# A change to a kernel

A Trainium2 kernel in raw Bass. Each change is traced through the code before it is run; then its result is given, and at the end why.

## The inputs

From the reference program:

~~~python
kernel_name = 'mk_xattn_ffn_d1_seqx_r4_3b887f'
~~~

The reference program's inputs, by name, type and shape:

~~~text
x: float32 [8, 512, 256]
ctx_1024: float32 [8, 1024, 256]
mask_BxS2_bf1: bool [8, 1024]
L0_xattn_Wq: float32 [1024, 256]
L0_xattn_Wkv: float32 [2048, 256]
L0_xattn_Wout: float32 [256, 1024]
L0_xattn_b_out: float32 [256]
L0_ffn_ln1_g: float32 [256]
L0_ffn_ln1_b: float32 [256]
L0_ffn_w1: float32 [1024, 256]
L0_ffn_b1: float32 [1024]
L0_ffn_ln2_g: float32 [1024]
L0_ffn_ln2_b: float32 [1024]
L0_ffn_w2: float32 [256, 1024]
L0_ffn_b2: float32 [256]
~~~

## The kernel

This version passes the check below. Parts that the changes do not touch are left out, as marked.

~~~python
from contextlib import ExitStack
import concourse.bass as bass
from concourse import mybir
ALU = mybir.AluOpType
ACT = mybir.ActivationFunctionType
F32 = mybir.dt.float32
F32R = mybir.dt.float32r
BF16 = mybir.dt.bfloat16
U8 = mybir.dt.uint8
P = 128
B, NQ, NKV, D = 8, 512, 1024, 256
HEADS, DH = 16, 64
QT = NQ // P
DC = D // P
QUAD = 4
PAIR = QUAD // 2
QUADS = HEADS // QUAD
STEPS = B * QUADS
SLOTS = QUAD * QT
KC = NKV // P
NH = NKV // 512
HID = 1024
HC = HID // P
EPS = 1e-5
MASKED = 3e38
LARGEST = 3.4e38
# ... lines 27 to 41 stand in the diff
HALVES = 2
CHUNKS = D // DH
KEYS = 256
TOKENS = NQ // HALVES
def step(at):
    return QUADS * at[0] + at[1]
def valid(at, dn):
    return not isinstance(at[0], int) or 0 <= step(at) + dn < STEPS
def wait(eng, sem, i, per, off):
    if isinstance(i, int) and per * i + off <= 0:
        return
    assert isinstance(i, int) or per + off > 0
    eng.wait_ge(sem, per * i + off)
def wait_batch(eng, sem, at, per, off):
    wait(eng, sem, at[0], per, off)
def wait_step(eng, sem, at, per, off):
    wait(eng, sem, at[0], per * QUADS, per * at[1] + off)
# ... lines 59 to 65 stand in the diff
    eng.sem_inc(passed, 1)
def at_lag(s, lag):
    x = (s - lag) % SLOTS
    return (s - lag) // SLOTS, x // QT, x % QT
def run_loop(eng, body):
    body((-1, QUADS - 1))
    for q in range(QUADS):
        body((0, q))
    with eng.Fori(1, B - 1) as b:
        for q in range(QUADS):
            body((b, q))
    for q in range(QUADS):
        body((B - 1, q))
    body((B, 0))
class Weights:
    def __init__(self, sb):
        self.t1, self.t2 = sb("t1", [P, DC, HID], F32R), sb("t2", [P, HC, D], F32R)
# ... lines 83 to 85 left out
def first_stage(nc, x, b_out, w1T, w2T, b1, n2, b2, weights, xnT, y, b1_kept):
    with ExitStack() as ctx:
        sb = lambda name, shape, dt=F32: ctx.enter_context(nc.sbuf_tensor(name, shape, dt))
        sem = lambda name: ctx.enter_context(nc.semaphore(name))
        rows, xn, yrow = sb("n_rows", [P, QT, D]), sb("n_xn", [P, QT, D]), sb("n_y", [P, QT, D])
        xnt = sb("n_xnt", [P, DC, NQ])
# ... lines 92 to 95 left out
        w1_raw, w2_raw = sb("w1_raw", [P, DC * HID]), sb("w2_raw", [P, HC * D])
# ... lines 97 to 101 left out
        ps = ctx.enter_context(nc.psum_tensor("n_ps", [P, DC, NQ], F32))
        sum_ps = ctx.enter_context(nc.psum_tensor("sum_ps", [P, 512], F32))
        n2_ps = ctx.enter_context(nc.psum_tensor("n2_ps", [P, 512], F32))
        loaded, bias_in, const, ident0 = sem("n_loaded"), sem("n_bias_in"), sem("n_const"), sem("n_ident0")
# ... lines 106 to 110 left out
        with nc.Block() as block:
            @block.sync
            def _(sp):
                sp.dma_start(rows[:], x[0].rearrange("(t p) d -> p t d", p=P)).then_inc(loaded, 16)
# ... lines 115 to 117 left out
                for dst, src in ((b1_raw, b1), (b2_row, b2)):
                    sp.dma_start(dst[:], src.unsqueeze(0).partition_broadcast(dst.shape[0])).then_inc(vec_in, 16)
# ... lines 120 to 122 left out
                for t in range(HALVES):
                    for h in range(HALVES):
                        first = 0 if h == t else DC
                        sp.dma_start(xnT[0, t, :, first:first + DC],
# ... lines 127 to 147 left out
            def _(pe):
# ... lines 149 to 154 left out
                for c in range(DC):
                    for t in range(QT):
                        last = pe.transpose(ps[:, c, t * P:(t + 1) * P], xn[:, t, c * P:(c + 1) * P], ident[:])
# ... lines 158 to 165 left out
            def _(act):
                for w, src, dst in ((1, w2_raw, below), (0, w1_raw, above)):
                    act.wait_ge(w_in[w], 16)
                    act.activation(dst[:], src[:], ACT.Abs, accum_out=abs_part[:, w:w + 1]).then_inc(absed, 1)
                act.wait_ge(const, 2)
                act.wait_ge(vec_in, 48)
                for c in range(HC):
                    last = act.activation(n2_cols[:, c], ones[:], ACT.Copy, scale=n2_sb[:, c:c + 1])
                last.then_inc(n2_ready, 1)
                act.wait_ge(turned, 1)
                act.activation(xnt[:], ps[:], ACT.Copy).then_inc(copied, 1)
            @block.vector
            def _(dve):
                dve.wait_ge(loaded, 16)
# ... lines 180 to 189 left out
                for t in range(QT):
                    last = dve.tensor_scalar(xn[:, t], rows[:, t], mv[:, t, 0:1], rstd[:, t:t + 1],
                                             ALU.subtract, ALU.mult)
# ... lines 193 to 199 left out
                then(dve.tensor_scalar(w_mean[:], sum_ps[:, 0:2], 1.0 / (HID * D), 1e-5, ALU.mult, ALU.max))
                then(dve.reciprocal(w_scale[:], w_mean[:]))
                then(dve.reciprocal(w_mean[:], w_scale[:]))
                for w, src, t in ((1, w2_raw, weights.t2), (0, w1_raw, weights.t1)):
                    scale = w_scale[:, w:w + 1]
                    then(dve.tensor_scalar(above[:], src[:], scale, 0.5, ALU.mult, ALU.is_gt))
                    then(dve.tensor_scalar(below[:], src[:], scale, -0.5, ALU.mult, ALU.is_lt))
                    dve.tensor_tensor(t[:].rearrange("p c n -> p (c n)"), above[:], below[:], ALU.subtract)\
# ... lines 208 to 210 left out
                then(dve.tensor_scalar(b1_scaled[:], b1_raw[:], w_scale[0:2, 0:1], None, ALU.mult))
                then(dve.tensor_copy(b1_hi[:], b1_scaled[:]))
                then(dve.tensor_tensor(b1_parts[:], b1_scaled[:], b1_hi[:].bitcast(F32), ALU.subtract))
# ... lines 214 to 216 left out
                dve.scalar_tensor_tensor(weights.shift_row[:], n2_ps[:, 0:D], w_mean[:, 1:2], b2_row[:],
                                         ALU.mult, ALU.add)
def attention_stage(nc, x, b_out, ctxT, mask, wq, wk, wv, wo, xnT, y):
    with ExitStack() as ctx:
        sb = lambda name, shape, dt=F32: ctx.enter_context(nc.sbuf_tensor(name, shape, dt))
        sem = lambda name: ctx.enter_context(nc.semaphore(name))
        raw_w, raw_in = sb("raw_w", [P, 2, 512]), sb("raw_in", [P, RAW, 512])
        ctx_hi, ctx_lo = (sb(f"ctx_{x}", [P, KC // HALVES, CHUNKS, P], F32R) for x in ("hi", "lo"))
        xn_hi, xn_lo = (sb(f"xn_{x}", [P, CHUNKS, TOKENS], F32R) for x in ("hi", "lo"))
        wq_hi, wq_lo = (sb(f"wq_{x}", [P, CHUNKS, QUAD * DH], F32R) for x in ("hi", "lo"))
        wk_hi, wk_lo = (sb(f"wk_{x}", [P, CHUNKS, QUAD * DH], F32R) for x in ("hi", "lo"))
        wv_hi, wv_lo = (sb(f"wv_{x}", [P, CHUNKS, QUAD * DH], F32R) for x in ("hi", "lo"))
        wo_hi, wo_lo = (sb(f"wo_{x}", [P, PAIR, D], F32R) for x in ("hi", "lo"))
        q_hi, q_lo = (sb(f"q_{x}", [P, PAIR, 2, NQ], F32R) for x in ("hi", "lo"))
        k_hi, k_lo = (sb(f"k_{x}", [P, QUAD, 512], F32R) for x in ("hi", "lo"))
# ... lines 232 to 234 left out
        unit_raw = sb("unit_raw", [P, 2, 512])
        u_half, u_raw = sb("u_half", [P, NQ]), sb("u_raw", [P, PAIR, NQ])
        u_hi, u_lo = (sb(f"u_{x}", [P, PAIR, NQ], F32R) for x in ("hi", "lo"))
# ... lines 238 to 240 left out
        low = sb("low", [P, SLOTS])
# ... lines 242 to 244 left out
        rowsum, rinv = sb("rowsum", [P, SLOTS]), sb("rinv", [P, SLOTS])
        ident = sb("ident", [P, P])
        s_ps = ctx.enter_context(nc.psum_tensor("s_ps", [P, 2, NH, 512], F32))
        t_ps = ctx.enter_context(nc.psum_tensor("t_ps", [P, 2, NQ], F32))
        m_ps = ctx.enter_context(nc.psum_tensor("m_ps", [P, HALVES, 512], F32))
        ident0, ident_ready = sem("ident0"), sem("ident_ready")
        bout_in, half_set, x_in = sem("bout_in"), sem("half_set"), sem("x_in")
        x_stat, x_aggr, x_vared, x_rstded = sem("x_stat"), sem("x_aggr"), sem("x_vared"), sem("x_rstded")
        x_normed, y_added = sem("x_normed"), sem("y_added")
        tile_stored = sem("tile_stored")
# ... lines 255 to 260 stand in the diff
        done = {k: sem(f"done_{k}") for k in PER_QUAD}
        freed = {k: sem(f"freed_{k}") for k in "kq"}
        o_copied, o_half = sem("o_copied"), sem("o_half")
        u_summed = sem("u_summed")
        scored, masked, exped = sem("scored"), sem("masked"), sem("exped")
        inverted, normed = sem("inverted"), sem("normed")
        turned, taken = sem("turned"), [sem("taken_act"), sem("taken_dve")]
        pv = sem("pv")
# ... lines 269 to 272 left out
        passed_dve, passed_pool, passed_sp = sem("passed_dve"), sem("passed_pool"), sem("passed_sp")
        passed_pe = sem("passed_pe")
        def unit_to_evacuate(s):
            if (s - 1) % SLOTS not in UNITS:
                return None
            kind, dn, m = UNITS[(s - 1) % SLOTS]
            return kind, dn + (s - 1) // SLOTS, m
# ... lines 280 to 285 left out
        block = ctx.enter_context(nc.Block())
        @block.sync
        def _(sp):
            def of_batch(b):
                return bass.ds(b, 1) if not isinstance(b, int) else slice(b, b + 1)
            def load_weights(at, kind, dn):
                if not valid(at, dn):
                    return
                if kind == "wq":
                    wait_step(sp, split["wv"], at, 2, 2 * dn)
                elif kind == "wk":
                    wait_step(sp, split["wo"], at, 2, 2 * dn - 2)
                elif kind == "wv":
                    wait_step(sp, split["wq"], at, 2, 2 * dn + 2)
                else:
                    if valid(at, 1):
                        wait_step(sp, split["wk"], at, 2, 4)
                    else:
                        wait_step(sp, split["wo"], at, 2, 0)
                w = {"wq": wq, "wk": wk, "wv": wv, "wo": wo}[kind]
                sp.dma_start(raw_w[:, WEIGHTS.index(kind) % 2], w[turn(at, dn)]).then_inc(loaded[kind], 16)
            def double_weights(at, kind):
                if not valid(at, 1):
                    return
                hi, lo = {"wq": (wq_hi, wq_lo), "wk": (wk_hi, wk_lo), "wv": (wv_hi, wv_lo)}[kind]
                wait_step(sp, split[kind], at, 2, 4)
                for w in (hi, lo):
                    for t in range(HALVES):
                        own, other = slice(t * DH, (t + 1) * DH), slice((1 - t) * DH, (2 - t) * DH)
                        if kind != "wk":
                            sp.dma_start(w[own, DC:CHUNKS].bitcast(F32), w[other, 0:DC].bitcast(F32))\
                                .then_inc(doubled[kind], 16)
                        else:
                            to = w[own, DC:CHUNKS].rearrange("p c (a h d) -> p c a h d", a=PAIR, h=2)
                            src = w[other, 0:DC].rearrange("p c (a h d) -> p c a h d", a=PAIR, h=2)
                            for h in range(2):
                                for c in range(DC):
# ... lines 323 to 336 stand in the diff
                stand_alone(sp, passed_sp)
                if kind == "ctx":
                    sp.dma_start(dst, ctxT[of_batch(b), :, m].rearrange("o p n -> p (o n)")).then_inc(piece_in[kind, m], 16)
                else:
                    src = xnT[of_batch(b), :, :, DC * m:DC * (m + 1)]
                    sp.dma_start(dst.rearrange("p (c n) -> p c n", c=DC), src.rearrange("o t p c n -> (o t p) c n"))\
                        .then_inc(piece_in[kind, m], 16)
            def load_tile(at):
                if valid(at, 1):
                    wait_step(sp, x_normed, at, 1, 1)
                    wait_step(sp, y_added, at, 1, 1)
                    stand_alone(sp, passed_sp)
                    n = (step(at) + X_AHEAD) % STEPS
                    rows = x.rearrange("b (t p) d -> (b t) p d", p=P)
                    src = rows[n:n + 1] if isinstance(n, int) else rows[bass.ds(n, 1)]
                    sp.dma_start(x_row[:], src.rearrange("o p d -> p (o d)")).then_inc(x_in, 16)
            def store_tile_of_y(at):
                if valid(at, 1):
                    b, t = at[0] + (at[1] + X_AHEAD) // QT, (at[1] + X_AHEAD) % QT
                    wait_step(sp, y_added, at, 1, 2)
                    stand_alone(sp, passed_sp)
                    sp.dma_start(y[of_batch(b), :, t].rearrange("o p d -> p (o d)"), y_row[:]).then_inc(tile_stored, 16)
            def store_tile_of_xn(at):
                if valid(at, 1):
                    b, tile = at[0] + (at[1] + X_AHEAD) // QT, (at[1] + X_AHEAD) % QT
                    t, cols = tile // HALVES, slice(tile % HALVES * P, (tile % HALVES + 1) * P)
                    wait_step(sp, done["x"], at, 1, 2)
                    stand_alone(sp, passed_sp)
                    for h in range(HALVES):
                        first = 0 if h == t else DC
                        sp.dma_start(xnT[of_batch(b), t, :, first:first + DC, cols].rearrange("o p c q -> p (o c) q"),
                                     x_t[h * DH:(h + 1) * DH].rearrange("p (c q) -> p c q", c=DC)).then_inc(tile_stored, 16)
            def double_queries(at, dn, m):
                if not valid(at, dn):
                    return
                wait_step(sp, done["q"], at, PAIR, PAIR * dn + m + 1)
# ... lines 373 to 376 left out
            def body(at):
                b, q = at
                for kind, m in TILES_IN[:RAW]:
                    load_tile_in(at, kind, m)
                load_weights(at, "wq", 1)
                load_tile(at)
                if q == 1:
                    if not (isinstance(b, int) and b == 0):
                        wait_step(sp, done["o"], at, 2, -2)
                        stand_alone(sp, passed_sp)
                        sp.dma_start(y[of_batch(b - 1)].rearrange("o p t d -> p (o t) d"), y_sb[:]).then_inc(y_stored, 16)
                        wait_batch(sp, y_stored, at, 16, 0)
                        stand_alone(sp, passed_sp)
                    sp.dma_start(y_sb[:], y[of_batch(b)].rearrange("o p t d -> p (o t) d")).then_inc(y_loaded, 16)
                if q == QUADS - 1 and valid(at, 1):
                    wait_batch(sp, bias_ready, at, 2, 2)
                    stand_alone(sp, passed_sp)
                    sp.dma_start(mask_raw[:], mask[b + 1:b + 2, :].partition_broadcast(P) if isinstance(b, int)
                                 else mask[bass.ds(b + 1, 1), :].partition_broadcast(P)).then_inc(mask_loaded, 16)
                load_weights(at, "wk", 1)
                if valid(at, 0):
                    double_queries(at, 0, 1)
                double_weights(at, "wq")
                for kind, m in TILES_IN[RAW:2 * RAW]:
                    load_tile_in(at, kind, m)
# ... lines 402 to 411 stand in the diff
            run_loop(sp, body)
            sp.wait_ge(done["o"], 2 * STEPS)
            sp.dma_start(y[B - 1], y_sb[:]).then_inc(y_stored, 16)
            sp.wait_ge(y_stored, 16 * B)
            sp.wait_ge(tile_stored, 16 * 3 * STEPS)
        def operands(job):
# ... lines 418 to 435 stand in the diff
            pool.wait_ge(ident0, 1)
            pool.affine_select(out=ident[:], in_=ident[:], compare_op=ALU.not_equal, fill=1.0, base=0,
                               pattern=[[-1, P]], channel_multiplier=1).then_inc(ident_ready, 1)
            pool.memset(half[:], -0.5).then_inc(half_set, 1)
            pool.wait_ge(half_set, 1)
            def before_split(at, kind, dn, m):
                if kind == "us":
                    wait_step(pool, u_ready, at, QUAD, QUAD * dn + 2 * (m + 1))
                    wait_step(pool, u_half_ready, at, QUAD, QUAD * dn + 2 * (m + 1))
# ... lines 445 to 476 stand in the diff
                        stand_alone(pool, passed_pool)
                        pool.tensor_scalar(mask_bias[:, 0], mask_raw[:], -MASKED, MASKED, ALU.mult,
                                           ALU.add).then_inc(bias_ready, 1)
                    if s == 2 and q == 0 and valid(at, 0):
                        wait_step(pool, masked, at, SLOTS, 0)
                        stand_alone(pool, passed_pool)
                        pool.tensor_scalar(mask_bias[:, 1], mask_raw[:], -MASKED, MASKED, ALU.mult,
                                           ALU.add).then_inc(bias_ready, 1)
                    dn, g, j = at_lag(s, 1)
                    if valid(at, dn):
                        t = QT * g + j
                        wait_step(pool, inverted, at, SLOTS, SLOTS * dn + t + 1)
                        tile = probs[:, t % (2 * QT)]
                        stand_alone(pool, passed_pool)
                        pool.tensor_scalar(tile, tile, rinv[:, t:t + 1], 1.0, ALU.mult, ALU.mult).then_inc(normed, 1)
                    todo = unit_to_evacuate(s)
                    if todo and todo[0] in "kq" and valid(at, todo[1]):
                        kind, dn, m = todo
                        wait_step(pool, unit_hi[kind], at, PER_QUAD[kind], PER_QUAD[kind] * dn + m + 1)
# ... lines 496 to 501 stand in the diff
                    if s == X_ADD and valid(at, 1):
                        if is_first(at):
                            pool.wait_ge(bout_in, 16)
                        wait_step(pool, tile_stored, at, 16 * 3, 16 * 3)
                        pool.tensor_tensor(y_row[:], x_row[:], bout[:], ALU.add).then_inc(y_added, 1)
            run_loop(pool, body)
        @block.tensor
        def _(pe):
            def in_halves(hi, lo, at_hi, at_lo, out, rows_in, rows_with, start, stop):
                for w, v in ((hi, at_hi), (hi, at_lo), (lo, at_hi)):
                    first, final = start and w is hi and v is at_hi, stop and w is lo
# ... lines 513 to 516 left out
            def project(kind, m):
                if kind == "k":
                    pair, sub = m // 2, m % 2
                    for c in range(CHUNKS):
                        last = in_halves(wk_hi, wk_lo, ctx_hi, ctx_lo,
                                         lambda t: m_ps[:, t, 0:KEYS].rearrange("p (a k) -> p a k", a=2),
                                         lambda w: w[:, c, pair * P:(pair + 1) * P],
                                         lambda v: v[:, 2 * sub:2 * sub + 2, c], c == 0, c == CHUNKS - 1)
                elif kind == "q":
                    for c in range(CHUNKS):
                        last = in_halves(wq_hi, wq_lo, xn_hi, xn_lo, lambda t: m_ps[:, t, 0:TOKENS],
                                         lambda w: w[:, c, m * P:(m + 1) * P], lambda v: v[:, c],
                                         c == 0, c == CHUNKS - 1)
                elif kind == "v":
                    for c in range(CHUNKS):
                        last = in_halves(ctx_hi, ctx_lo, wv_hi, wv_lo, lambda t: m_ps[:, t, 0:D],
                                         lambda w: w[:, m, c], lambda v: v[:, c], c == 0, c == CHUNKS - 1)
# ... lines 534 to 540 left out
            def transpose_slot(at, dn, g, j):
                for h in range(2):
                    wait_step(pe, taken[h], at, SLOTS, SLOTS * dn + QT * g + j)
                if j == 0:
                    wait_step(pe, normed, at, SLOTS, SLOTS * dn + QT * (g + 1))
                stand_alone(pe, passed_pe)
# ... lines 547 to 555 left out
            def score(at, s):
                g, j = s // QT, s % QT
                wait_step(pe, exped, at, SLOTS, s - 1)
                if j == 0:
                    if g % 2 == 0:
                        wait_step(pe, q_copied[g // 2], at, 64, 64)
                        wait_step(pe, done["k"], at, 4, g + 2)
# ... lines 563 to 570 left out
            def values(at, dn, g, turns):
                if g == 0:
                    wait_step(pe, done["v"], at, 4, 4 * dn + 4)
                if not turns:
                    for r in range(2):
                        wait_step(pe, taken[r], at, SLOTS, SLOTS * dn + QT * (g + 1))
                now = v_sb[:, turn(at, dn) % 2]
                for j in range(QT):
                    for r in range(2):
                        out = m_ps[r * DH:(r + 1) * DH, 0].rearrange("p (t h q) -> p t h q", t=QT, h=2)
                        chunk = pt[:, j, :, r * (NQ // 2):(r + 1) * (NQ // 2)].rearrange("p h (t q) -> p t h q", t=QT)
                        last = pe.matmul(out, now[:, g, 2 * j + r], chunk, start=j == 0, stop=j == QT - 1)
                    last.then_inc(pv, 1)
            def ready(at, kind, dn, m):
                if kind == "k":
                    if m == 0:
# ... lines 587 to 601 stand in the diff
            def taken_before(at, s):
                for back in range(1, SLOTS):
                    dn, slot = (s - back) // SLOTS, (s - back) % SLOTS
                    if slot == X_UNIT and valid(at, dn + 1):
                        wait_step(pe, done["x"], at, 1, dn + 2)
                    if at_lag(slot, PV_LAG)[2] == QT - 1 and valid(at, dn + at_lag(slot, PV_LAG)[0]):
                        for taken_half in (u_half_ready, u_ready):
                            wait_step(pe, taken_half, at, QUAD,
                                      QUAD * (dn + at_lag(slot, PV_LAG)[0]) + at_lag(slot, PV_LAG)[1] + 1)
                        return
                    if slot in UNITS and valid(at, dn + UNITS[slot][1]):
                        kind, ahead, m = UNITS[slot]
                        for gone in {"v": (done["v"],), "o": (o_copied, o_half)}.get(kind) or (freed[kind],):
                            wait_step(pe, gone, at, PER_QUAD[kind], PER_QUAD[kind] * (dn + ahead) + m + 1)
                        return
            def body(at):
                for s in range(SLOTS):
# ... lines 619 to 625 left out
                    if s in UNITS and valid(at, UNITS[s][1]):
# ... lines 627 to 629 left out
                        project(kind, m).then_inc(unit[kind], 1)
                    if jv == QT - 1:
                        taken_before(at, s)
                    if s == X_UNIT and valid(at, 1):
                        wait_step(pe, x_normed, at, 1, 2)
                        for c in range(DC):
                            last = pe.transpose(m_ps[:, 1, c * P:(c + 1) * P], x_n[:, c * P:(c + 1) * P], ident[:])
                        last.then_inc(unit["x"], 1)
# ... lines 638 to 642 left out
        def _(act):
            def evacuate(at, s, kind, dn, m):
                n = PER_QUAD[kind] * dn + m
                wait_step(act, unit[kind], at, PER_QUAD[kind], n + 1)
                if kind == "v":
                    if m == 0:
                        wait_step(act, pv, at, SLOTS, SLOTS * (dn - 1))
                    chunks = v_sb[:, turn(at, dn) % 2, :, m::KC // HALVES].rearrange("p g t d -> p t g d")
                    act.activation(chunks, m_ps[:, :, 0:D].rearrange("p t (g d) -> p t g d", g=QUAD), ACT.Copy)\
                        .then_inc(done["v"], 1)
                    return
                place = RING.index(UNITS[(s - 1) % SLOTS])
                kind0, ahead, m0 = RING[place - 2]
                ahead += (s - 1) // SLOTS - (1 if place < 2 else 0)
                if valid(at, ahead):
                    wait_step(act, done[kind0], at, PER_QUAD[kind0], PER_QUAD[kind0] * ahead + m0 + 1)
                if kind == "o":
                    act.activation(unit_raw[:, place % 2], m_ps[:, 1], ACT.Copy).then_inc(o_copied, 1)
                else:
                    act.activation(halves(unit_raw[:, place % 2]), m_ps[:, :, 0:KEYS], ACT.Copy,
                                   scale=1.0 if kind == "k" else -DH ** -0.5).then_inc(freed[kind], 1)
            def round_unit(at, s, kind, dn, m):
# ... lines 665 to 670 stand in the diff
                act.activation(pt[:, j, 0], t_ps[:, 0], ACT.Copy).then_inc(taken[0], 1)
            def body(at):
                for s in range(SLOTS):
                    du, gu, ju = at_lag(s, U_LAG)
                    if s == X_UNIT + 1 and valid(at, 1):
                        wait_step(act, unit["x"], at, 1, 2)
                        wait_step(act, tile_stored, at, 16 * 3, 16 * 3)
                        act.activation(x_t[:], m_ps[:, 1, 0:D], ACT.Copy).then_inc(done["x"], 1)
                    if ju == QT - 1 and valid(at, du):
                        wait_step(act, pv, at, SLOTS, SLOTS * du + QT * (gu + 1))
                        wait_step(act, u_summed, at, PAIR, PAIR * du + gu // 2)
                        own, other = (slice(0, DH), slice(DH, P)) if gu % 2 == 0 else (slice(DH, P), slice(0, DH))
                        act.activation(u_half[own], m_ps[other, 0], ACT.Copy).then_inc(u_half_ready, 1)
# ... lines 684 to 689 left out
                        take_chunk(at, dt, gt, jt)
                    de, ge, je = at_lag(s, 1)
                    if valid(at, de):
                        t = QT * ge + je
                        wait_step(act, masked, at, SLOTS, SLOTS * de + t + 1)
                        if je == 0:
                            wait_step(act, turned, at, SLOTS, SLOTS * de + QT * (ge - 1))
                        act.activation(probs[:, t % (2 * QT)], s_ps[:, t % 2], ACT.Exp, bias=low[:, t:t + 1],
# ... lines 698 to 703 stand in the diff
        @block.vector
        def _(dve):
            def add_output(at, s, dn, m, half):
                n = PER_QUAD["o"] * dn + m
                dst = y_sb[:, 2 * m:2 * m + 2].rearrange("p t d -> p (t d)")
                if half == 0:
                    wait_step(dve, unit["o"], at, 2, n + 1)
                    if m == 0:
                        wait_batch(dve, y_loaded, at, 16, 16 * ((at[1] + dn) // QUADS + 1))
                    dve.tensor_tensor(dst, m_ps[:, 0], dst, ALU.add).then_inc(o_half, 1)
                else:
                    wait_step(dve, o_half, at, 2, n + 1)
                    wait_step(dve, o_copied, at, 2, n + 1)
                    dve.tensor_tensor(dst, unit_raw[:, RING.index(UNITS[(s - 1) % SLOTS]) % 2], dst, ALU.add)\
                        .then_inc(done["o"], 1)
            def take_chunk(at, dn, g, j):
                wait_step(dve, turned, at, SLOTS, SLOTS * dn + QT * g + j + 1)
                wait_step(dve, pv, at, SLOTS, SLOTS * dn + QT * g + j - 3)
                dve.tensor_copy(pt[:, j, 1], t_ps[:, 1]).then_inc(taken[1], 1)
            def body(at):
                for s in range(SLOTS):
                    for kind, dn, m in JOBS.get(s, []) if is_first(at) else ():
                        if has_job(at, kind, dn):
                            src, hi, lo = operands((kind, dn, m))
                            wait_split(dve, at, kind, dn, 2 * m + 1)
                            dve.tensor_tensor(lo, src, hi.bitcast(F32), ALU.subtract).then_inc(split[kind], 1)
                    du, gu, ju = at_lag(s, U_LAG)
                    if ju == QT - 1 and valid(at, du):
                        own = slice(0, DH) if gu % 2 == 0 else slice(DH, P)
                        wait_split(dve, at, "us", du - 1, 2 * (gu // 2 + 1))
                        wait_step(dve, pv, at, SLOTS, SLOTS * du + QT * (gu + 1))
# ... lines 735 to 742 left out
                    if valid(at, 0):
                        wait_step(dve, scored, at, SLOTS, s + 1)
                        if s == 0 and at[1] % 2 == 0:
                            wait_batch(dve, bias_ready, at, 2, 1 + at[1] // 2)
                        stand_alone(dve, passed_dve)
                        tile = s_ps[:, s % 2]
                        bias = mask_bias[:, at[1] // 2].rearrange("p (h k) -> p h k", h=NH)
                        dve.tensor_tensor_reduce(out=tile, in0=tile, in1=bias, scale=1.0, scalar=LARGEST,
                                                 op0=ALU.add, op1=ALU.min,
                                                 accum_out=low[:, s:s + 1]).then_inc(masked, 1)
                    de, ge, je = at_lag(s, 1)
                    if valid(at, de):
# ... lines 755 to 760 stand in the diff
                        add_output(at, s, *todo[1:], 1)
                    if s == X_STATS and valid(at, 1):
                        wait_step(dve, x_in, at, 16, 32)
                        dve.bn_stats(x_stats[:], x_row[:]).then_inc(x_stat, 1)
                    if s == X_MEAN and valid(at, 1):
                        wait_step(dve, x_stat, at, 1, 2)
                        stand_alone(dve, passed_dve)
                        dve.bn_aggr(x_mv[:], x_stats[:]).then_inc(x_aggr, 1)
# ... lines 769 to 771 left out
                    if s == X_NORM and valid(at, 1):
                        wait_step(dve, unit["x"], at, 1, 1)
                        wait_step(dve, x_rstded, at, 1, 2)
                        dve.tensor_scalar(x_n[:], x_row[:], x_mv[:, 0:1], x_rstd[:, 0:1],
                                          ALU.subtract, ALU.mult).then_inc(x_normed, 1)
# ... lines 777 to 782 left out
def feedforward_stage(nc, g1, n1, g2, weights, b1_kept, y, out):
    with ExitStack() as ctx:
        sb = lambda name, shape, dt=F32: ctx.enter_context(nc.sbuf_tensor(name, shape, dt))
        sem = lambda name: ctx.enter_context(nc.semaphore(name))
        t1, t2, shift_row = weights.t1, weights.t2, weights.shift_row
        ident, half = sb("ident_f", [P, P]), sb("half_f", [P, QT])
        g1_sb, n1_sb, g2_row = sb("g1_sb", [P, DC]), sb("n1_sb", [P, DC]), sb("g2_row", [P, HID])
        y_in, yb = sb("y_in", [P, 2, QT, D]), sb("yb", [P, 2, QT, D])
        z, hn, ht = sb("z", [P, 2, D]), sb("hn", [P, 2, D]), sb("ht", [P, 2, DC, P])
        ht_hi, ht_lo = sb("ht_hi", [P, 2, DC, P], F32R), sb("ht_lo", [P, 2, DC, P], F32R)
# ... lines 793 to 799 left out
        f_ps = ctx.enter_context(nc.psum_tensor("f_ps", [P, 2, HID], F32))
        g_ps = ctx.enter_context(nc.psum_tensor("g_ps", [P, HC, P], F32))
        h_ps = ctx.enter_context(nc.psum_tensor("h_ps", [P, 512], F32))
        o_ps = ctx.enter_context(nc.psum_tensor("o_ps", [P, 512], F32))
# ... lines 804 to 818 left out
        def loop(eng, body):
            body(-1)
            body(0)
            with eng.Fori(1, PAIRS - 1) as i:
# ... lines 823 to 825 left out
        block = ctx.enter_context(nc.Block())
        @block.sync
        def _(sp):
            for u in range(2):
                sp.sem_inc(out_stored[u], 16)
            def body(i):
                for n in (1, 2):
                    b = 2 * i + n
                    if not isinstance(i, int) or 0 <= b < B:
                        wait(sp, z_ready, i, TILES, QT * (n - 1))
                        wait(sp, yb_ready, i, TILES, QT * (n - 1))
                        src = y[b:b + 1] if isinstance(i, int) else y[bass.ds(b, 1)]
                        sp.dma_start(y_in[:, n % 2], src.rearrange("o p t d -> p (o t) d")).then_inc(y_in_s[n % 2], 16)
# ... lines 839 to 846 left out
            for dst, src in ((g1_sb, g1), (n1_sb, n1), (g2_row, g2.unsqueeze(0).partition_broadcast(P))):
                sp.dma_start(dst[:], src).then_inc(vec_in, 16)
# ... lines 849 to 857 left out
        def _(pool):
# ... lines 859 to 864 left out
            def body(i):
                for s in range(TILES):
                    if tile_ok(i, s, NORM_LAG):
# ... lines 868 to 873 left out
                        pool.tensor_tensor(gm[:, r], gn[:, r], g2_row[:], ALU.mult).then_inc(gm_ready, 1)
# ... lines 875 to 877 left out
                    if tile_ok(i, s, -PARTS_LEAD):
                        x = s + PARTS_LEAD
                        wait(pool, h_hi, i, TILES, x + 1)
                        pool.tensor_tensor(ht_lo[:, x % 2], ht[:, x % 2], ht_hi[:, x % 2].bitcast(F32),
                                           ALU.subtract).then_inc(h_lo, 1)
# ... lines 883 to 890 left out
        def _(pe):
            pe.wait_ge(const, 2)
            pe.wait_ge(b1_in, 16)
            def body(i):
                for s in range(TILES):
# ... lines 896 to 902 left out
                    if tile_ok(i, s, -H_LEAD):
# ... lines 904 to 906 left out
                        for c in range(DC):
                            last = pe.transpose(h_ps[:, c * P:(c + 1) * P], hn[:, x % 2, c * P:(c + 1) * P], ident[:])
                        last.then_inc(h_turned, 1)
                    if tile_ok(i, s, 0):
                        wait(pe, h_lo, i, TILES, s + 1)
                        wait(pe, gelued, i, TILES, s - 1)
                        for c in range(DC):
# ... lines 914 to 932 left out
        def _(act):
            def body(i):
                for s in range(TILES):
# ... lines 936 to 942 left out
                    if tile_ok(i, s, TURN_LAG):
# ... lines 944 to 947 left out
                        act.activation(gt_hi[:, r], g_ps[:], ACT.Copy).then_inc(g_hi, 1)
                    if tile_ok(i, s, -H_LEAD):
# ... lines 950 to 954 left out
                        for c in range(DC):
# ... lines 956 to 965 left out
        def _(dve):
            dve.memset(mv[:], 1.0).then_inc(mv_set, 1)
            dve.wait_ge(mv_set, 1)
            def normalize(dst, rows, s, kind):
                q = (s - 1) % 2
                return dve.tensor_scalar(dst, rows, mv[:, q, kind, 0:1], rstd[:, q, kind:kind + 1],
                                         ALU.subtract, ALU.mult)
            def body(i):
                for s in range(TILES):
                    q = s % 2
                    if tile_ok(i, s, OUT_LAG):
# ... lines 977 to 982 left out
                        dve.scalar_tensor_tensor(out_sb[:, u, t], o_ps[:, 0:D], weights.scale[:, 1:2], yb[:, u, t],
                                                 ALU.mult, ALU.add).then_inc(out_ready, 1)
# ... lines 985 to 999 left out
                    if stats_ok(i, s):
# ... lines 1001 to 1015 left out
                        stand_alone(dve, passed)
# ... lines 1017 to 1025 left out
                    if tile_ok(i, s, TURN_LAG):
                        r = (s - TURN_LAG) % 2
                        wait(dve, g_hi, i, TILES, s - TURN_LAG + 1)
                        dve.tensor_tensor(gt_lo[:, r], g_ps[:], gt_hi[:, r].bitcast(F32),
                                          ALU.subtract).then_inc(g_lo, 1)
                    if tile_ok(i, s, STATS_LAG):
                        r = (s - STATS_LAG) % 2
                        wait(dve, rstded, i, TILES, stats_done(s))
                        dve.scalar_tensor_tensor(gbias[:, r:r + 1], mv[:, q, 0, 0:1], -1.0, rstd[:, q, 0:1],
                                                 ALU.mult, ALU.mult).then_inc(gbiased, 1)
            loop(dve, body)
def build(nc, x, ctxT, mask, wq, wk, wv, wo, b_out, g1, n1, w1T, b1, g2, n2, w2T, b2, out):
    xnT = nc.dram_tensor("xn_scratch", (B + 1, HALVES, DH, CHUNKS, TOKENS), F32, kind="Internal").ap()
    b1_kept = nc.dram_tensor("b1_scratch", (2, HID), F32, kind="Internal").ap()
    y = nc.dram_tensor("y_scratch", (B + 1, P, QT, D), F32, kind="Internal").ap()
    with ExitStack() as ctx:
        weights = Weights(lambda name, shape, dt=F32: ctx.enter_context(nc.sbuf_tensor(name, shape, dt)))
        first_stage(nc, x, b_out, w1T, w2T, b1, n2, b2, weights, xnT, y, b1_kept)
        attention_stage(nc, x, b_out, ctxT, mask, wq, wk, wv, wo, xnT, y)
        feedforward_stage(nc, g1, n1, g2, weights, b1_kept, y, out)
def lay_out(inputs):
    import numpy as np
    get = {k: np.asarray(v) for k, v in inputs.items()}
    inner = HEADS * DH
    cols = QUAD * DH
    def quads(w):
        return np.ascontiguousarray(w.reshape(QUADS, cols, DC, P).transpose(0, 3, 2, 1)).reshape(QUADS, P, DC * cols)
    def swapped_above(w):
        heads = quads(w).reshape(QUADS, HALVES, DH, DC, PAIR, 2, DH).copy()
        heads[:, 1] = heads[:, 1, :, :, :, ::-1]
        return heads.reshape(QUADS, P, DC * cols)
# ... lines 1057 to 1059 left out
    wkv = get["L0_xattn_Wkv"]
    return {
        "x": get["x"],
        "ctxT": own_first(get["ctx_1024"].reshape(B, HALVES, KC // HALVES, P, DC, HALVES, DH))
                  .transpose(0, 1, 5, 2, 4, 3).reshape(B, P, KC // HALVES, CHUNKS * P),
        "mask": get["mask_BxS2_bf1"],
        "wq": quads(get["L0_xattn_Wq"]),
        "wk": swapped_above(wkv[:inner]),
        "wv": quads(wkv[inner:]),
        "wo": np.ascontiguousarray(get["L0_xattn_Wout"].reshape(D, QUADS, PAIR, 2 * DH).transpose(1, 3, 2, 0))
                .reshape(QUADS, P, PAIR * D),
        "b_out": get["L0_xattn_b_out"],
        "g1": np.ascontiguousarray(get["L0_ffn_ln1_g"].reshape(DC, P).T),
        "n1": np.ascontiguousarray(get["L0_ffn_ln1_b"].reshape(DC, P).T),
        "w1T": np.ascontiguousarray(get["L0_ffn_w1"].reshape(HID, DC, P).transpose(2, 1, 0)).reshape(P, DC * HID),
        "b1": get["L0_ffn_b1"],
        "g2": get["L0_ffn_ln2_g"],
        "n2": np.ascontiguousarray(get["L0_ffn_ln2_b"].reshape(HC, P).T),
        "w2T": np.ascontiguousarray(get["L0_ffn_w2"].reshape(D, HC, P).transpose(2, 1, 0)).reshape(P, HC * D),
        "b2": get["L0_ffn_b2"],
# ... lines 1080 to 1094 left out
~~~

## The check

Each version is built for the chip and then run in the instruction-level simulator with its race detector on. The run must end, and the outputs must be finite and agree with the reference within bounds. A version can fail by a data race, a semaphore race, a deadlock, NaN or inf, wrong values, a read of memory that it has not written, or a refusal by the build. The simulator fills memory that was never written with NaN and refuses most reads of bytes that still belong to an earlier tile.

## Change 1, to the kernel above

~~~diff
--- before.py
+++ after.py
@@ -27,15 +27,16 @@
 T_LAG, PV_LAG, U_LAG = 6, 7, 8
 X_STATS, X_MEAN, X_VAR, X_ADD, X_NORM = 0, 1, 3, 4, 4
 UNITS = {0: ("v", 0, 1), 1: ("q", 0, 1), 3: ("k", 0, 2), 4: ("k", 0, 3), 5: ("v", 0, 2), 7: ("v", 0, 3),
-         8: ("q", 1, 0), 9: ("o", -1, 0), 11: ("k", 1, 0), 12: ("o", -1, 1), 13: ("k", 1, 1), 15: ("v", 1, 0)}
+         8: ("q", 1, 0), 9: ("k", 1, 0), 11: ("o", -1, 0), 12: ("o", -1, 1), 13: ("k", 1, 1), 15: ("v", 1, 0)}
 X_UNIT = 6
 RING = [UNITS[s] for s in range(SLOTS) if s in UNITS and UNITS[s][0] != "v"]
 PER_QUAD = {"k": 4, "q": 2, "v": 4, "o": 2, "x": 1}
 X_AHEAD = QT + 1
-JOBS = {0: [("us", -1, 0)], 2: [("wq", 1, 0)], 3: [("xn", 1, 0)], 4: [("xn", 1, 1)], 5: [("wk", 1, 0)],
-        8: [("us", -1, 1)], 9: [("ctx", 1, 0)], 10: [("ctx", 1, 1), ("wv", 1, 0)], 11: [("ctx", 1, 2)],
-        12: [("ctx", 1, 3)], 15: [("wo", 0, 0)]}
-PIECES = {"wo": 1, "wk": 1, "ctx": 4, "wq": 1, "xn": 2, "wv": 1, "us": 2}
+JOBS = {0: [("us", -1, 0)], 2: [("wq", 1, 0)], 5: [("wk", 1, 0)], 8: [("us", -1, 1)], 10: [("wv", 1, 0)],
+        15: [("wo", 0, 0)]}
+TILE_SPLITS = {2: [("xn", 0), ("xn", 1)], 6: [("ctx", 0), ("ctx", 1)], 10: [("ctx", 2), ("ctx", 3)]}
+PIECES = {"wo": 1, "wk": 1, "wq": 1, "wv": 1, "us": 2}
+TILES_OF = {"xn": 2, "ctx": 4}
 WEIGHTS = ("wq", "wk", "wv", "wo")
 TILES_IN = [("xn", 0), ("xn", 1), ("ctx", 0), ("ctx", 1), ("ctx", 2), ("ctx", 3)]
 RAW = 2
@@ -59,7 +60,9 @@
 def turn(at, dn):
     return (at[1] + dn) % QUADS
 def has_job(at, kind, dn):
-    return valid(at, dn) and (kind not in ("xn", "ctx") or turn(at, dn) == 0)
+    return valid(at, dn)
+def takes_tiles(at):
+    return at[1] == QUADS - 1 and valid(at, 1)
 def is_first(at):
     return isinstance(at[0], int) and at[0] < 0
 def stand_alone(eng, passed):
@@ -255,6 +258,8 @@
         loaded = {w: sem(f"loaded_{w}") for w in WEIGHTS}
         piece_in = {(kind, m): sem(f"in_{kind}{m}") for kind, m in TILES_IN}
         split = {k: sem(f"split_{k}") for k in PIECES}
+        tile_hi = {k: sem(f"tile_hi_{k}") for k in TILES_OF}
+        tile_split = {k: sem(f"tile_split_{k}") for k in TILES_OF}
         doubled = {w: sem(f"doubled_{w}") for w in ("wq", "wk", "wv")}
         unit = {k: sem(f"unit_{k}") for k in PER_QUAD}
         unit_hi = {k: sem(f"unit_hi_{k}") for k in "kq"}
@@ -323,14 +328,13 @@
                                     sp.dma_start(to[:, c, :, h].bitcast(F32), src[:, c, :, 1 - h].bitcast(F32))\
                                         .then_inc(doubled[kind], 16)
             def load_tile_in(at, kind, m):
-                if not has_job(at, kind, 1):
+                if not takes_tiles(at):
                     return
                 b, p = at[0] + 1, TILES_IN.index((kind, m))
                 user = (p - RAW) % len(TILES_IN)
                 before, m0 = TILES_IN[user]
-                count = 2 * (m0 + 1)
-                wait_batch(sp, split[before], at, 2 * PIECES[before],
-                           count + (2 * PIECES[before] if p >= RAW else 0))
+                wait_batch(sp, tile_split[before], at, TILES_OF[before],
+                           m0 + 1 + (TILES_OF[before] if p >= RAW else 0))
                 dst = raw_in[:, p % RAW]
                 if kind == "xn" and m == 0:
                     wait_step(sp, tile_stored, at, 16 * 3, 16 * 3)
@@ -402,10 +406,10 @@
                 load_weights(at, "wv", 1)
                 double_weights(at, "wk")
                 store_tile_of_y(at)
+                for kind, m in TILES_IN[2 * RAW:]:
+                    load_tile_in(at, kind, m)
                 store_tile_of_xn(at)
                 double_queries(at, 1, 0)
-                for kind, m in TILES_IN[2 * RAW:]:
-                    load_tile_in(at, kind, m)
                 load_weights(at, "wo", 0)
                 double_weights(at, "wv")
             sp.dma_start(bout[:], b_out.unsqueeze(0).partition_broadcast(P)).then_inc(bout_in, 16)
@@ -418,18 +422,17 @@
             kind, _, m = job
             if kind == "us":
                 return u_raw[:, m], u_hi[:, m], u_lo[:, m]
-            if kind in ("ctx", "xn"):
-                src = raw_in[:, TILES_IN.index((kind, m)) % RAW]
-                if kind == "ctx":
-                    return src.rearrange("p (c n) -> p c n", c=CHUNKS), ctx_hi[:, m], ctx_lo[:, m]
-                return src.rearrange("p (c n) -> p c n", c=DC), xn_hi[:, DC * m:DC * (m + 1)], xn_lo[:, DC * m:DC * (m + 1)]
             hi, lo = {"wq": (wq_hi, wq_lo), "wk": (wk_hi, wk_lo), "wv": (wv_hi, wv_lo), "wo": (wo_hi, wo_lo)}[kind]
             return raw_w[:, WEIGHTS.index(kind) % 2].rearrange("p (c n) -> p c n", c=DC), hi[:, 0:DC], lo[:, 0:DC]
+        def tile_operands(kind, m):
+            src = raw_in[:, TILES_IN.index((kind, m)) % RAW]
+            if kind == "ctx":
+                return src.rearrange("p (c n) -> p c n", c=CHUNKS), ctx_hi[:, m], ctx_lo[:, m]
+            return src.rearrange("p (c n) -> p c n", c=DC), xn_hi[:, DC * m:DC * (m + 1)], xn_lo[:, DC * m:DC * (m + 1)]
         def wait_split(eng, at, kind, dn, count):
-            if kind in ("ctx", "xn"):
-                wait_batch(eng, split[kind], at, 2 * PIECES[kind], count + 2 * PIECES[kind] * ((at[1] + dn) // QUADS))
-            else:
-                wait_step(eng, split[kind], at, 2 * PIECES[kind], count + 2 * PIECES[kind] * dn)
+            wait_step(eng, split[kind], at, 2 * PIECES[kind], count + 2 * PIECES[kind] * dn)
+        def wait_tiles(eng, at, kind, dn, count):
+            wait_batch(eng, tile_split[kind], at, TILES_OF[kind], count + TILES_OF[kind] * ((at[1] + dn) // QUADS))
         @block.gpsimd
         def _(pool):
             pool.memset(ident[:], 0.0).then_inc(ident0, 1)
@@ -445,32 +448,18 @@
                     pool.tensor_tensor(u_raw[:, m], u_raw[:, m], u_half[:], ALU.add).then_inc(u_summed, 1)
                     wait_step(pool, u_summed, at, PAIR, PAIR * dn + m + 1)
                     return
-                if kind in ("ctx", "xn"):
-                    wait_batch(pool, piece_in[kind, m], at, 16, 16 * ((at[1] + dn) // QUADS + 1))
-                else:
-                    wait_step(pool, loaded[kind], at, 16, 16 * (dn + 1))
+                wait_step(pool, loaded[kind], at, 16, 16 * (dn + 1))
                 if kind == "wo":
                     wait_step(pool, unit["o"], at, 2, 2 * dn)
-                if kind == "wk" or (kind == "ctx" and m == 0):
+                if kind == "wk":
                     wait_step(pool, unit["k"], at, 4, 4 * dn)
-                if kind == "wq" or (kind == "xn" and m == 0):
+                if kind == "wq":
                     wait_step(pool, unit["q"], at, 2, 2 * dn)
-                if kind == "wv" or (kind == "ctx" and m == 0):
+                if kind == "wv":
                     wait_step(pool, unit["v"], at, 4, 4 * dn)
             def body(at):
                 b, q = at
                 for s in range(SLOTS):
-                    jobs = [j for j in JOBS.get(s, []) if has_job(at, j[0], j[1])]
-                    for kind, dn, m in jobs:
-                        before_split(at, kind, dn, m)
-                        src, hi, lo = operands((kind, dn, m))
-                        if is_first(at):
-                            wait_split(pool, at, kind, dn, 2 * m)
-                        stand_alone(pool, passed_pool)
-                        pool.tensor_scalar(hi, src, 1.0, 1.0, ALU.mult, ALU.mult).then_inc(split[kind], 1)
-                        if not is_first(at):
-                            wait_split(pool, at, kind, dn, 2 * m + 1)
-                            pool.tensor_tensor(lo, src, hi.bitcast(F32), ALU.subtract).then_inc(split[kind], 1)
                     if s == 12 and q == QUADS - 1 and valid(at, 1):
                         wait_batch(pool, mask_loaded, at, 16, 32)
                         wait_step(pool, masked, at, SLOTS, 0)
@@ -496,6 +485,17 @@
                         pool.tensor_tensor(halves(part(kind, m, k_lo, q_lo)), halves(unit_raw[:, RING.index(UNITS[(s - 1) % SLOTS]) % 2]),
                                            halves(part(kind, m, k_hi, q_hi)).bitcast(F32), ALU.subtract)\
                             .then_inc(done[kind], 1)
+                    jobs = [j for j in JOBS.get(s, []) if has_job(at, j[0], j[1])]
+                    for kind, dn, m in jobs:
+                        before_split(at, kind, dn, m)
+                        src, hi, lo = operands((kind, dn, m))
+                        if is_first(at):
+                            wait_split(pool, at, kind, dn, 2 * m)
+                        stand_alone(pool, passed_pool)
+                        pool.tensor_scalar(hi, src, 1.0, 1.0, ALU.mult, ALU.mult).then_inc(split[kind], 1)
+                        if not is_first(at):
+                            wait_split(pool, at, kind, dn, 2 * m + 1)
+                            pool.tensor_tensor(lo, src, hi.bitcast(F32), ALU.subtract).then_inc(split[kind], 1)
                     if s == X_VAR and valid(at, 1):
                         wait_step(pool, x_vared, at, 1, 2)
                         pool.tensor_tensor(x_rstd[:], x_var[:], half[:], ALU.pow).then_inc(x_rstded, 1)
@@ -587,15 +587,15 @@
                         wait_split(pe, at, "wk", dn, 2)
                         wait_step(pe, doubled["wk"], at, 256, 256 * dn + 256)
                     if m < 2:
-                        wait_split(pe, at, "ctx", dn, 4 * (m + 1))
+                        wait_tiles(pe, at, "ctx", dn, 2 * (m + 1))
                 elif kind == "q" and m == 0:
                     wait_split(pe, at, "wq", dn, 2)
                     wait_step(pe, doubled["wq"], at, 64, 64 * dn + 64)
-                    wait_split(pe, at, "xn", dn, 4)
+                    wait_tiles(pe, at, "xn", dn, 2)
                 elif kind == "v" and m == 0:
                     wait_split(pe, at, "wv", dn, 2)
                     wait_step(pe, doubled["wv"], at, 64, 64 * dn + 64)
-                    wait_split(pe, at, "ctx", dn, 2)
+                    wait_tiles(pe, at, "ctx", dn, 1)
                 elif kind == "o" and m == 0:
                     wait_split(pe, at, "wo", dn, 2)
                     wait_split(pe, at, "us", dn, 4)
@@ -665,6 +665,15 @@
                 wait_step(act, freed[kind], at, PER_QUAD[kind], PER_QUAD[kind] * dn + m + 1)
                 act.activation(part(kind, m, k_hi, q_hi), halves(unit_raw[:, RING.index(UNITS[(s - 1) % SLOTS]) % 2]),
                                ACT.Copy).then_inc(unit_hi[kind], 1)
+            def round_tile(at, kind, m):
+                wait_batch(act, piece_in[kind, m], at, 16, 32)
+                if kind == "xn":
+                    wait_step(act, unit["q"], at, 2, 2)
+                else:
+                    wait_step(act, unit["k"], at, 4, 4 if m >= DC else 3)
+                    wait_step(act, unit["v"], at, 4, m + 1)
+                src, hi, lo = tile_operands(kind, m)
+                act.activation(hi, src, ACT.Copy).then_inc(tile_hi[kind], 1)
             def take_chunk(at, dn, g, j):
                 wait_step(act, turned, at, SLOTS, SLOTS * dn + QT * g + j + 1)
                 wait_step(act, pv, at, SLOTS, SLOTS * dn + QT * g + j - 3)
@@ -698,6 +707,8 @@
                                        scale=-1.0, accum_out=rowsum[:, t:t + 1]).then_inc(exped, 1)
                     if todo and todo[0] in "kq" and valid(at, todo[1]):
                         round_unit(at, s, *todo)
+                    for kind, m in TILE_SPLITS.get(s, []) if takes_tiles(at) else ():
+                        round_tile(at, kind, m)
                     if burst and valid(at, dt):
                         take_chunk(at, dt, gt, jt)
             run_loop(act, body)
@@ -755,6 +766,10 @@
                         t = QT * ge + je
                         wait_step(dve, exped, at, SLOTS, SLOTS * de + t + 1)
                         dve.reciprocal(rinv[:, t:t + 1], rowsum[:, t:t + 1]).then_inc(inverted, 1)
+                    for kind, m in TILE_SPLITS.get(s, []) if takes_tiles(at) else ():
+                        src, hi, lo = tile_operands(kind, m)
+                        wait_batch(dve, tile_hi[kind], at, TILES_OF[kind], TILES_OF[kind] + m + 1)
+                        dve.tensor_tensor(lo, src, hi.bitcast(F32), ALU.subtract).then_inc(tile_split[kind], 1)
                     if burst and valid(at, dt):
                         take_chunk(at, dt, gt, jt)
                     if todo and todo[0] == "o" and valid(at, todo[1]):
~~~

### Trace

1. The diff in order.
 - `UNITS` swaps slots 9 and 11: `k(1,0)` is now at 9 and `o(-1,0)` at 11, so `RING` and the `unit_raw` halves change.
 - `JOBS` loses the xn and ctx tiles. `TILE_SPLITS` places them at slots 2, 6 and 10. `takes_tiles` is added.
 - New semaphores `tile_hi` and `tile_split`.
 - `load_tile_in` waits on `tile_split`. SP loads ctx 2 and 3 before `store_tile_of_xn`.
 - `operands` is divided into two. `wait_tiles` is added.
 - Pool drops the tile waits, and its job block moves below the k/q evacuation.
 - PE waits on `wait_tiles`.
 - Act gains `round_tile`, and DVE gains the `lo` subtraction.

2. Are the tile counts right? Tiles run at (-1,3), (0,3) .. (6,3), eight times; (7,3) fails `valid(at, 1)`. DVE waits `tile_hi` at TILES_OF*b + TILES_OF + m + 1, which is m+1 at b=-1 and 2+m+1 (xn) at b=0. These match Act's increments. PE's `q` wait at (-1,3) is -2+2+2 = 2, and `k(1,0)` wants ctx 2. At (0,0) with dn=1 the ctx wait for `k(1,1)` is 4, already reached.

3. Is `raw_in` overwritten early? Half 0 holds xn0, ctx0, ctx2. Loading ctx0 waits xn count 1 at b=-1, ctx2 waits ctx count 1, and the next batch's xn0 waits 4b+3, the third ctx tile. DVE increments after its own read, which follows Act's read through `tile_hi`. This holds.

4. Can Act overwrite `ctx_hi` or `xn_hi` while PE reads? At (0,3), xn waits unit q = 8; the last q project of step 3 is at slot 1. ctx 0 and 1 wait k = 15, which is `k(0,2)`, the last user of chunks 0 and 1, and v = 12+m+1. ctx 2 and 3 wait k = 16 and v = 15 and 16. DVE's `lo` writes inherit these through `tile_hi`. The removed ctx/xn waits in `before_split` are thus replaced.

5. Are the new operands legal? Act copies fp32 SBUF to F32R SBUF, as `round_unit` does. DVE subtracts SBUF operands starting at partition 0, and the shapes agree ([P,4,128] for ctx, [P,2,256] for xn). Nothing illegal appears.

6. Is there a cycle? Act slot 2 needs xn, which SP loads at the start of its body. Act slot 6 needs ctx0 and ctx1, behind SP's `double_weights(at, "wq")` (Pool slot 2) and xn splits (DVE slot 2). Act slot 10 needs ctx2 and ctx3, behind `wk` (Pool slot 5), `y_added` (Pool slot 4) and DVE slot 6. PE slot 9 needs ctx 2 (DVE slot 6) and `doubled["wk"]`, issued before ctx2. PE slot 11 needs `us` from Pool slot 8. Every printed dependence goes to an earlier point.

7. Does the early `k(1,0)` overwrite keys in use? Its rounding is at Act slot 10 and touches the first head pair, scored through slot 7. Act has already waited `masked` for t=8 at slot 9, which follows those scores. Ordered.

8. Now `unit_raw`. The new `RING` is q(0,1)=0, k(0,2)=1, k(0,3)=2, q(1,0)=3, k(1,0)=4, o0=5, o1=6, k(1,1)=7. `evacuate` waits only on `RING[place - 2]`, and only `if valid(at, ahead)`. Place 7 writes half 1, and its predecessor is o0 with dn=-1. At steps -1 and 0 that is invalid, so no wait is issued. The last user of half 1 is then q(1,0), place 3: Pool reads it at slot 9 to form `q_lo`, incrementing `done["q"]`. In the old ring place 7 followed k(1,0) at place 5, which followed q(1,0), so the chain was explicit. Does something else order Pool slot 9 before Act slot 14?

9. Step -1, body (-1,3). Pool slot 9 precedes Pool's `wv` rounding at slot 10. In the first body DVE begins slot 10 with `wait_split(dve, at, kind, dn, 2 * m + 1)` for wv, then increments `tile_split["ctx"]` to 4. PE's `k(1,1)` waits for 4 and Act waits for that unit. Ordered, indirectly.

10. Step 0, body (0,0). DVE has no first-body jobs here, tiles are not taken, and the ctx count is already 4. Candidate paths from Pool slot 9 or later:
 - `done["q"]`: read by SP's `double_queries(at, 1, 0)`; PE's printed use is `q_copied[0]` at the next step's g=0.
 - `done["k"]` of `k(1,0)`: needed by scores of step 1; place 6, o1, is invalid at step 0.
 - `split["wv"]`: reaches PE through `doubled["wv"]` at slot 15, after slot 13.
 - `normed`: PE slot 10 (lag 6: g=1, j=0) wants 8, whose last increment is Pool slot 8, before the read. The next wait, for 12, is at slot 14.
 - `u_summed` and `us`: step -1 has none, so counts are 0.
 - `masked`, `exped`, `inverted`, `scored`: DVE, Act and PE only.

11. PE's `k(1,1)` project at slot 13 waits through `taken_before`: o1 and o0 are invalid, so it stops at slot 10's `u_half_ready` and `u_ready`, from Act and DVE. Act's `evacuate` call lies in the omitted lines before the printed `take_chunk`; every later line of that body up to `take_chunk` is printed and lacks it. So even slot 14's `turned` cannot come first. Act's `activation(halves(unit_raw[:, 1]), ...)` for k(1,1) is unordered with Pool's `tensor_tensor` reading those bytes. The Trainium skill's overview says engines run in parallel and synchronize only through semaphores, so distance in slots orders nothing.

12. Elsewhere: at step 1 and later o0 is valid, and place 5 waits for q(1,0), so the chain closes. At steps 31 and 32, o0's predecessor is invalid, but `score` waits `done["k"]` in step 31, and DVE's later `masked` increments cover its step-31 reads before step 32. At step 1, place 0 is covered by `done["k"]` through PE's first score.

13. Weighing: the counts, tile waits and progress hold. The one open pair is Pool's q(1,0) read against Act's k(1,1) write in `unit_raw` half 1 at step 0, left unordered on every schedule because the ring wait falls on a unit that does not exist yet. Values would probably survive the usual timing, but a race detector that follows semaphores should report it. The forecast is a data race; the remaining doubt is an ordering in omitted lines.

Verdict before the run: it fails with a data race (chance of passing: 27 in 100).

### Result

The version failed with a data race.

~~~text
RaceCondition: Single-core race (core 0)
WRITE(unit_raw) without proper synchronization with prior op READ(unit_raw) which is Pool instruction #47, but this WRITE is only synchronized with Pool instructions through #45.
Prior Instruction I-1185 :  PL TensorTensor wait:S[unit_hi_q]>=3 out=[dt.float32r@q_lo_set:[[2048, 128], [1, 512]]] in=[dt.float32@unit_raw_set+512:[[1024, 128], [1, 512]], dt.float32@q_hi_set:[[2048, 128], [1, 512]]] op=AluOpType.subtract  update:S[done_q]++1
Current Instruction I-12365 : ACT Activation wait:S[unit_k]>=6 out=[dt.float32@unit_raw_set+512:[[1024, 128], [1, 512]]] in=[dt.float32@m_ps_set:[[1024, 128], [512, 2], [1, 256]], 0, 1, 0] func=ActivationFunctionType.Copy  update:S[freed_k]++1
~~~

## Trying a fix

Steps 8 to 11 found this: Pool #47 (`unit_hi_q` 3) reads the q(1,0) half of `unit_raw`; Act's k(1,1) write (`unit_k` 6) is synchronized only through Pool #45. `evacuate` must wait for the nearest valid earlier user of that half, as `taken_before` already searches.

~~~diff
--- before.py
+++ after.py
@@ -653,8 +653,10 @@
                     return
                 place = RING.index(UNITS[(s - 1) % SLOTS])
-                kind0, ahead, m0 = RING[place - 2]
-                ahead += (s - 1) // SLOTS - (1 if place < 2 else 0)
-                if valid(at, ahead):
-                    wait_step(act, done[kind0], at, PER_QUAD[kind0], PER_QUAD[kind0] * ahead + m0 + 1)
+                for back in range(2, len(RING) + 1, 2):
+                    kind0, ahead, m0 = RING[place - back]
+                    ahead += (s - 1) // SLOTS - (1 if place < back else 0)
+                    if valid(at, ahead):
+                        wait_step(act, done[kind0], at, PER_QUAD[kind0], PER_QUAD[kind0] * ahead + m0 + 1)
+                        break
                 if kind == "o":
                     act.activation(unit_raw[:, place % 2], m_ps[:, 1], ACT.Copy).then_inc(o_copied, 1)
~~~

At step 0, k(1,1) now passes over the invalid o0 and waits `done["q"]` at 3, Pool's increment after the read. At step 32, o0 falls back to `done["o"]` at 61. Every added wait names an earlier completion, so no cycle appears, and loop bodies still stop at the first predecessor. The remaining risk is a second race that this one hid, perhaps around the moved tile splits; their printed counts agree, so passing is likely. Chance of passing: 85 in 100.

The patched version passed the check.

The run confirms that no further fault stops this program in the simulator; the patched version was not run on a chip. The patch cures the fault: it orders k(1,1) at step 0 after Pool's read and keeps the new slots and tile splits. The search also adds waits at other places in steps -1, 0, 1, 31 and 32, where other waits already give the order. The wait for 61 at step 32, for one, repeats an order that step 12 already traced through `masked`.

## Why change 1 failed

The rule that decides the case is the Trainium skill's: engines synchronize only through semaphores, so where a reuse wait is skipped, the reuse is ordered only if another chain of waits orders it.

Before the change, place 5 held k(1,0), valid at step 0; it waited for q(1,0), and place 7 waited for it.

With the wait skipped, a late Pool on a chip could subtract from k data and spoil `q_lo`; how often is not run.

The trace in hindsight. The forecast was right, and by the real cause: step 8 found the skipped ring wait, and steps 10 and 11 closed off the other paths from Pool to Act at step 0. Step 11 rested on left-out lines for the place of the `evacuate` call; the result settles that nothing there orders the pair. Step 9's claim that step -1 is ordered agrees with the first run's naming step 0, though that run stopped at one pair; the patched version adds a wait at step -1 too, so its pass does not test that claim alone. Step 13's guess that values would survive was not run.

To carry over. When units are reordered in a ring whose reuse wait is skipped for an invalid predecessor, list the last valid user of each half for the first and last steps, and find the wait, or the chain of waits, that covers it there.
